# A change to a kernel

A Trainium2 kernel in raw Bass. Each change is traced through the code before it is run; then its result is given, and at the end why.

## The inputs

From the reference program:

~~~python
kernel_name = 'mk_xattn_ffn_d1_seqx_r8_8334b7'
~~~

The reference program's inputs, by name, type and shape:

~~~text
x: float32 [32, 56, 128]
ctx_1024: float32 [32, 1500, 128]
mask_Bx1xSxS2_ik1: int32 [32, 1, 56, 1500]
L0_xattn_Wq: float32 [128, 128]
L0_xattn_bq: float32 [128]
L0_xattn_Wk: float32 [128, 128]
L0_xattn_bk: float32 [128]
L0_xattn_Wv: float32 [128, 128]
L0_xattn_bv: float32 [128]
L0_xattn_Wo: float32 [128, 128]
L0_xattn_bo: float32 [128]
L0_ffn_w1: float32 [512, 128]
L0_ffn_w2: float32 [128, 512]
~~~

## The kernel

This version passes the check below. Parts that the changes do not touch are left out, as marked.

~~~python
from contextlib import ExitStack
import concourse.bass as bass
from concourse import mybir
F32 = mybir.dt.float32
F32R = mybir.dt.float32r
BF16 = mybir.dt.bfloat16
I32 = mybir.dt.int32
ALU = mybir.AluOpType
ACT = mybir.ActivationFunctionType
AX = mybir.AxisListType
B, SQ, D = 32, 56, 128
SK = 1500
H = 16
HD = D // H
FF = 4 * D
KC = 125
NC = SK // KC
SEG = 4 * KC
NSEG = SK // SEG
RT = 4
HT = H // RT
TR = HT * HD
QH = SQ // 2
UC = HT * QH
TC = 2 * UC
ONE = QH
PAIR = 2 * SQ
NW = NC // 2
NV = H // 2
VT = 4 * HD
VH = 2 * HD
NT = B * SQ // PAIR
BIG = float(2 ** 30)
TURN = (0, 1, 2, 0)
MAGIC = 1.5 * 2 ** 23
EPS = 1e-5
RSQRT_BITS = float(0x5F3759DF)
AHEAD = {"T": 2, "K": 2, "F": 2, "V": 1, "M": 1, "R": 1, "D": -1, "sum": 2, "some": 2, "neg": 1, "own": -1}
NGRP = 4
NBANK = 3
OF_PAIR = "OHGUY"
BANKED = "TKFVMRDOHGUYXQZWB"
TAKEN_BY_DVE = "FMRQZWDBOHUY"
COUNT = {"T": 3, "K": 3, "F": 1, "V": 3, "M": 24, "R": 1, "D": 1}
def order(text):
    tokens = []
    for word in text.split():
        kind = word.rstrip("0123456789")
        n = int(word[len(kind):] or 0)
        tokens += [("M", 3 * n + u) for u in range(3)] if kind == "M" else [(kind, n)]
    return tokens
STEADY = order("""
    own s0 T0 T1 D f0 M0 T2 S1 M1 P0 V0 S2 M2 K0 sum S3 M3 M4 some P1 V1 S4 M5 F K1 S5 M6 M7 neg K2 P2 R V2
""")
def with_more(more, ahead=(-1, 0, 1, 2), base=STEADY):
    at = {order(word)[0]: order(text) for word, text in more.items()}
    out = []
    for slot in base:
        if AHEAD.get(slot[0], 0) in ahead:
            out.append(slot)
        out += at.get(slot, [])
    return out
PROJECT = {"S1": "O", "P0": "rows0", "P1": "rows1"}
FEED_FORWARD = {"f0": "H", "S1": "G", "P0": "hid0", "V0": "hid1", "S3": "hid2", "some": "hid3", "P1": "U", "S4": "Y"}
LEAD = "T0 T1 T2 sum " + " ".join(f"M{n}" for n in range(8)) + " neg R some F K0 K1 K2 V0 V1 V2"
PASS = {
    "open": order("T0 T1 T2 X0 Q0 sum some F K0 K1 K2"),
# ... lines 68 to 77 left out
PREVIOUS = {"lead": "open", "first_even": "lead", "first_odd": "first_even", "even": "odd", "odd": "even",
            "last_even": "odd", "last_odd": "last_even", "tail": "last_odd"}
NG = 4
NP = 6
FLAT = {how: [s for s in PASS[how] if s[0] in BANKED] for how in PASS}
def banks(slots):
    bank = {s: (n - len(slots)) % NBANK for n, s in enumerate(slots)}
    return bank
BANK = {how: banks(FLAT[how]) for how in PASS}
def uses(how, bank):
    return sum(b == bank for b in BANK[how].values())
def fills_before(how, i, bank):
    first = sum(uses(h, bank) for h in ("open", "lead", "first_even", "first_odd"))
    body = uses("even", bank) + uses("odd", bank)
    if how in ("even", "odd"):
        return first + (i - 1) * body + (uses("even", bank) if how == "odd" else 0)
    order = ["open", "lead", "first_even", "first_odd", None, "last_even", "last_odd", "tail"]
    return sum((B // 2 - 2) * body if h is None else uses(h, bank) for h in order[:order.index(how)])
def before(how, slot):
    bank, at = BANK[how][slot], FLAT[how].index(slot)
    here = [s for s in FLAT[how][:at] if BANK[how][s] == bank]
    if here:
        return here[-1], 0
    if how == "open":
        return None, 0
    there = PREVIOUS[how]
    return [s for s in FLAT[there] if BANK[there][s] == bank][-1], 1
def xattn_ffn(nc, x, ctx_in, mask, wq, bq, wk, bk, wv, bv, wo, bo, w1, w2, out):
    es = ExitStack()
    with es:
        def sb(name, shape, dt=F32):
            return es.enter_context(nc.sbuf_tensor(name, shape, dt))
        def sem(name):
            return es.enter_context(nc.semaphore(name))
        ident = sb("ident", [128, 128])
        ident_bf = sb("ident_bf", [128, 128], BF16)
        ones_bf = sb("ones_bf", [128, 128], BF16)
        ones_f = sb("ones_f", [128, 128])
        head_of_row = sb("head_of_row", [128, 2, HT, QH])
        own_query = sb("own_query", [128, QH])
        mask_of = sb("mask_of", [128, 2, HT, QH], F32R)
# ... lines 119 to 146 left out
        mask_sb = sb("mask_sb", [128, 2, 2, SK], I32)
        ctx_t = sb("ctx_t", [D, 2, SK])
        keys = sb("keys", [D, 2, SK])
        keys_r = sb("keys_r", [D, 2, SK], F32R)
        masked = sb("masked", [128, 2, 2, SK], F32R)
        vals = sb("vals", [KC, NC, NV, 2, VH])
        qry = sb("qry", [D, 2, TC])
        qry_r = sb("qry_r", [D, 2, TC], F32R)
        shift = sb("shift", [128, 2, 2, UC], F32R)
        mask_sum_junk = sb("mask_sum_junk", [128, 2, SEG], BF16)
        mask_sum = sb("mask_sum", [128, 2])
        some_diag = sb("some_diag", [128, 2, QH], BF16)
        q_flag = sb("q_flag", [D, SQ])
        seg_max = sb("seg_max", [UC, 2, RT, NSEG])
# ... lines 161 to 175 left out
        ps_s = es.enter_context(nc.psum_tensor("ps_s", [128, RT, 512], F32))
        ps_v = es.enter_context(nc.psum_tensor("ps_v", [128, 512], F32))
        ps_p = es.enter_context(nc.psum_tensor("ps_p", [128, NBANK, 512], F32))
# ... lines 179 to 186 left out
        mask_loaded = [sem("mask_loaded0"), sem("mask_loaded1")]
# ... lines 188 to 190 left out
        bank_full = [sem(f"bank_full{k}") for k in range(NBANK)]
        ctx_t_ready = sem("ctx_t_ready")
        keys_ready = sem("keys_ready")
        keys_rounded = sem("keys_rounded")
        vals_ready = sem("vals_ready")
        mask_biased = sem("mask_biased")
        mask_summed = sem("mask_summed")
        some_diag_ready = sem("some_diag_ready")
        q_flag_ready = sem("q_flag_ready")
        qry_ready = sem("qry_ready")
        seg_done = sem("seg_done")
        neg_max_ready = sem("neg_max_ready")
        shift_ready = sem("shift_ready")
        scores_ready = [sem("scores_ready_low"), sem("scores_ready_high")]
# ... lines 205 to 211 left out
        bo_folded = sem("bo_folded")
# ... lines 213 to 223 left out
        bo_added = sem("bo_added")
# ... lines 225 to 234 left out
        def batch(i, off=0):
            return 2 * i + off, i + off // 2, off % 2
        def later(bt, n):
            b, k, p = bt
            return b + n, k + (p + n) // 2, (p + n) % 2
        def wait(e, semaphore, value):
            if not isinstance(value, int) or value > 0:
                e.wait_ge(semaphore, value)
# ... lines 243 to 251 left out
        def pair_of(st):
            return st[1] - 1
        def number(slot, st):
            kind, n = slot
            if kind in AHEAD:
                return (st[0] + AHEAD[kind]) * COUNT[kind] + n + 1
            return pair_of(st) + 1 if kind in OF_PAIR else n + 1
        def wait_bank_free(e, slot, how, st):
            last, ago = before(how, slot)
            if last is not None:
                e.wait_ge(left_bank[last[0]], number(last, later(st, -ago)))
        def wait_bank_full(e, slot, how, st):
            k = BANK[how][slot]
            turn = FLAT[how][:FLAT[how].index(slot) + 1]
            e.wait_ge(bank_full[k], fills_before(how, st[1], k) + sum(BANK[how][s] == k for s in turn))
        def steps(e, step):
            step(batch(0, 0), "first_even")
            step(batch(0, 1), "first_odd")
            with e.Fori(1, B // 2 - 1) as i:
                step(batch(i, 0), "even")
                step(batch(i, 1), "odd")
            step(batch(B // 2 - 1, 0), "last_even")
            step(batch(B // 2 - 1, 1), "last_odd")
        block = es.enter_context(nc.Block())
        @block.sync
        def _(sp):
            def load_mask(e, p, at_mask):
                rows = mask_flat[bass.ds(at_mask, SQ * SK)].rearrange("(m i k) -> i m k", m=2, k=SK)
                for t in range(RT):
                    part, cut = mask_sb[TR * t:TR * t + QH, p], SEG * TURN[t]
                    e.dma_start(part[:, :, 0:SK - cut], rows[:, :, cut:SK]).then_inc(mask_loaded[p], 16)
                    if cut:
                        e.dma_start(part[:, :, SK - cut:SK], rows[:, :, 0:cut]).then_inc(mask_loaded[p], 16)
            def load(bt):
                b, k, p = bt
                at_ctx, at_mask = b * (SK * D), b * (SQ * SK)
                turned, taken = NSEG * (b - 1), NSEG * (b - 1)
                if not isinstance(b, int):
                    at_ctx, at_mask = sp.snap(at_ctx), sp.snap(at_mask)
                    turned, taken = sp.snap(turned), sp.snap(taken)
                wait(sp, ctx_t_ready, turned)
                src = ctx_flat[bass.ds(at_ctx, SK * D)].rearrange("(c k d) -> k c d", k=KC, d=D)
                sp.dma_start(ctx_sb[:, p], src).then_inc(ctx_loaded[p], 16)
                if isinstance(b, int) and b < 2:
                    sp.wait_ge(mask_cleared, b + 1)
                wait(sp, mask_biased, taken)
                if isinstance(b, int) and b == 2:
                    sp.wait_ge(mask_summed, 2)
                load_mask(sp, p, at_mask)
            def store(bt):
                t, rows = pair_of(bt), PAIR * D
                at, added = t * rows, t + 1
                if not isinstance(t, int):
                    at, added = sp.snap(at), sp.snap(added)
                sp.wait_ge(out_ready, added)
                src = x_flat[:, bass.ds(t * D if isinstance(t, int) else sp.snap(t * D), D)]
                sp.dma_start(out_flat[bass.ds(at, rows)].rearrange("(r d) -> r d", d=D), src).then_inc(stored, 16)
            def step(bt):
                b, k, p = bt
                loop = not isinstance(b, int)
                if loop or b + 3 < B:
                    load(later(bt, 3))
                if p == 1 and (loop or b > 1):
                    store(bt)
# ... lines 316 to 332 left out
            for t in range(2):
                for g in range(4):
                    at = VH * (4 * t + g)
                    sp.dma_start(wo_rows[VT * g:VT * g + VH, t, :], wo[at:at + VH, :]).then_inc(wo_rows_loaded, 16)
            step(batch(0, 0))
            step(batch(0, 1))
# ... lines 339 to 343 left out
            store(batch(B // 2, 1))
            sp.wait_ge(stored, 16 * NT)
        N_WQ = 2
        N_WO = 3
        N_WO_ROWS = 8
        N_MASK = RT + sum(c > 0 for c in TURN)
        @block.gpsimd
        def _(pool):
            made = 0
            def put(ins):
                nonlocal made
                made += 1
                ins.then_inc(zeroed, 1)
                pool.wait_ge(zeroed, made)
            put(pool.memset(ident[:], 0.0))
            put(pool.affine_select(out=ident[:], in_=ident[:], compare_op=ALU.not_equal, fill=1.0,
                                   base=0, pattern=[[-1, 128]], channel_multiplier=1))
            put(pool.tensor_copy(ident_bf[:], ident[:]))
            for t in range(RT):
                rows = slice(TR * t, TR * (t + 1))
                put(pool.tensor_copy(own_query[rows], ident[rows, TR * t:TR * t + QH]))
            src = own_query[:].rearrange("p (m a i) -> p m a i", m=1, a=1).to_broadcast([128, 2, HT, QH])
            put(pool.tensor_scalar(mask_of[:], src, -BIG, None, ALU.mult))
            put(pool.memset(ones_f[:], 1.0))
            pool.tensor_copy(ones_bf[:], ones_f[:]).then_inc(consts, 1)
            pool.wait_ge(consts, 1)
            put(pool.memset(head_of_row[:], 1.0))
            for t in range(RT):
# ... lines 372 to 379 left out
            for a in range(2):
                put(pool.tensor_copy(den_of_row[:].rearrange("p (g a r) -> p g a r", g=4, a=2)[:, :, a, :],
                                     ident[:].rearrange("p (g a r) -> p g a r", g=4, a=2)[:, :, 1, :]))
            pool.memset(wo_rows[:], 0.0).then_inc(halves_known, 1)
            def query(bt):
                b, k, p = bt
                pool.wait_ge(q_flag_ready, b + 1)
                for low in range(2):
                    wait(pool, scores_ready[low], 2 * NW * (b - 1))
                src = q_flag[:].rearrange("p (m a i) -> p m a i", m=2, a=1).to_broadcast([D, 2, HT, QH])
                pool.tensor_tensor(qry[:, p].rearrange("p (m a i) -> p m a i", m=2, a=HT), head_of_row[:], src,
                                   ALU.mult).then_inc(qry_ready, 1)
                pool.tensor_tensor(qry_r[:, p].rearrange("p (m a i) -> p m a i", m=2, a=HT), head_of_row[:], src,
                                   ALU.mult).then_inc(qry_ready, 1)
            def round_keys(bt, n):
                b, k, p = bt
                at = slice(n * SEG, (n + 1) * SEG)
                pool.wait_ge(keys_ready, NSEG * b + n + 1)
                pool.tensor_tensor(keys_r[:, p, at], keys[:, p, at], ones_f[:, 0:1].to_broadcast([D, SEG]),
                                   ALU.mult).then_inc(keys_rounded, 1)
            def find_masked(bt):
                b, k, p = bt
                for n in range(NSEG):
                    at = slice(n * SEG, (n + 1) * SEG)
                    if isinstance(b, int) and n == 0:
                        pool.wait_ge(mask_loaded[p], 16 * N_MASK * (k + 1))
                    pool.tensor_scalar(masked[:, p, :, at], mask_sb[:, p, :, at], 0.0, None, ALU.is_equal)\
                        .then_inc(mask_biased, 1)
            def step(bt):
                round_keys(bt, 0)
                round_keys(bt, 1)
                query(bt)
                find_masked(bt)
                round_keys(bt, 2)
            find_masked(batch(0, 0))
            query(batch(0, 0))
            for n in range(NSEG):
                round_keys(batch(0, 0), n)
            step(batch(0, 1))
            step(batch(0, 2))
            pool.wait_ge(xn_ready, NGRP)
            pool.wait_ge(bo_folded, 1)
            bo_b = bo_sb[:].rearrange("p (a d) -> p a d", a=1).to_broadcast([PAIR, NT, D])
            pool.tensor_tensor(x_rows[:], x_rows[:], bo_b, ALU.add).then_inc(bo_added, 1)
            pool.wait_ge(bo_added, 1)
            step(batch(0, 3))
            with pool.Fori(2, B // 2) as i:
# ... lines 427 to 429 left out
        def _(act):
            act.dma_start(ctx_sb[:, 0], ctx_flat[0:SK * D].rearrange("(c k d) -> k c d", k=KC, d=D))\
                .then_inc(ctx_loaded[0], 16)
            act.dma_start(wk_sb[:], wk).then_inc(wk_loaded, 16)
            act.dma_start(bk_sb[:], bk.rearrange("(p a) -> p a", a=1)).then_inc(wk_loaded, 16)
            def sum_mask(bt):
                b, k, p = bt
                act.wait_ge(mask_loaded[p], 16 * N_MASK * (k + 1))
                wait(act, some_diag_ready, b)
                for m in range(2):
                    act.activation(mask_sum_junk[:, m], mask_sb[:, p, m, 0:SEG], ACT.Abs,
                                   accum_out=mask_sum[:, m:m + 1]).then_inc(mask_summed, 1)
            def take(slot, how, st):
                kind, n = slot
                b, k, p = later(st, AHEAD.get(kind, 0))
                if kind not in "TKVXG":
                    return
                bank = ps_p[:, BANK[how][slot], :]
                wait_bank_full(act, slot, how, st)
                if kind == "T":
                    act.activation(ctx_t[:, p, n * SEG:(n + 1) * SEG], bank[:, 0:SEG], ACT.Copy)\
                        .then_inc(ctx_t_ready, 1)
                elif kind == "X":
                    if n >= 2:
                        act.wait_ge(q_copied, n - 1)
                    act.activation(xnt[:, n % 2, :], bank[:, 0:4 * PAIR], ACT.Copy).then_inc(xn_copied, 1)
                elif kind == "G":
                    act.activation(gelu, bank[0:PAIR, :], ACT.Gelu, scale=row_stat[:, 13:14]).then_inc(gelu_done, 1)
                elif kind == "K":
                    for low in range(2):
                        wait(act, scores_ready[low], 2 * (NW * (b - 2) + 2 * (n + 1)))
                    act.activation(keys[:, p, n * SEG:(n + 1) * SEG], bank[:, 0:SEG], ACT.Identity,
                                   bias=bk_sb[:, 0:1]).then_inc(keys_ready, 1)
                else:
                    wait(act, pv_done, NSEG * (b - 1) + n + 1)
                    act.activation(vals[:, 4 * n:4 * n + 4, :, 0, :].rearrange("p c v r -> p (c v) r"),
                                   bank[0:KC, :].rearrange("p (v r) -> p v r", r=VH), ACT.Copy)\
                        .then_inc(vals_ready, 1)
            def exps(bt, n):
                b, k, p = bt
                wait(act, pv_done, NSEG * b + (2 * n + 1 - NP) // NG + 1)
                at = 2 * n % NP
                for low in range(2):
                    act.wait_ge(scores_ready[low], 2 * (NW * b + n + 1))
                    src = ps_s[0:KC, 2 * low:2 * low + 2, 0:2 * TC].rearrange("p t (j x) -> p t j x", j=2)
                    dst = probs[:, at:at + 2, 2 * low:2 * low + 2, :].rearrange("p j t x -> p t j x")
                    act.activation(dst, src, ACT.Exp).then_inc(exp_done, 1)
            def sum_weights():
                act.wait_ge(ff_loaded, 32)
                act.activation(wtern[:, 0, :], w1_sb[:].rearrange("p a i -> p (a i)"), ACT.Abs,
                               accum_out=wsum[:, 0:1]).then_inc(wsum_ready, 1)
                act.activation(wtern[:, 1, :], w2_sb[:], ACT.Abs, accum_out=wsum[:, 1:2]).then_inc(wsum_ready, 1)
            def step(bt, how):
                for slot in PASS[how]:
                    kind, n = slot
                    if kind in ("S", "f"):
                        exps(bt, n)
                    elif kind == "sum":
                        sum_mask(later(bt, 2))
                    elif kind == "abs":
                        sum_weights()
                    elif kind in BANKED:
                        take(slot, how, bt)
# ... lines 493 to 498 left out
        def _(pe):
            pe.wait_ge(consts, 1)
            def fill(slot, how, st):
# ... lines 502 to 536 left out
                if kind == "K":
                    pe.wait_ge(ctx_t_ready, NSEG * b + n + 1)
                if kind == "F":
                    pe.wait_ge(some_diag_ready, b + 1)
                if kind == "R":
# ... lines 542 to 557 left out
                elif kind == "R":
# ... lines 559 to 589 left out
                else:
                    for a in range(FF // D):
                        mm = pe.matmul(bank[0:PAIR, 0:D], hid_t[:, a, :], w2t[:, a, :],
                                       start=(a == 0), stop=(a == FF // D - 1))
                mm.then_inc(bank_full[BANK[how][slot]], 1)
            def maxima(how, st, units):
                b, k, p = later(st, AHEAD["M"])
                if units[0] == 0:
                    pe.wait_ge(qry_ready, 2 * (b + 1))
                for s in range(NSEG):
                    if 2 * RT * s in units:
                        pe.wait_ge(keys_rounded, NSEG * b + s + 1)
                        pe.wait_ge(mask_biased, NSEG * (b + 1))
                for n in units:
                    wait_bank_free(pe, ("M", n), how, st)
                for first in (True, False):
                    for n in units:
                        (s, m), t = divmod(n // RT, 2), n % RT
                        bank = ps_p[0:UC, BANK[how]["M", n], 0:SEG]
                        rows = slice(TR * t, TR * (t + 1)) if first else slice(TR * t, TR * t + QH)
                        if first:
                            pe.matmul(bank, qry_r[rows, p, UC * m:UC * (m + 1)],
                                      keys_r[rows, p, s * SEG:(s + 1) * SEG], start=True, stop=False)
                        else:
                            at = (s - TURN[t]) % NSEG * SEG
                            pe.matmul(bank, mask_of[rows, m].rearrange("p a i -> p (a i)"),
                                      masked[rows, p, m, at:at + SEG], start=False, stop=True)\
                                .then_inc(bank_full[BANK[how]["M", n]], 1)
            def open_scores(bt, n):
                b, k, p = bt
                wait(pe, exp_done, 2 * (NW * b + n))
                for j in range(2):
                    for t in range(RT):
                        rows, at = slice(TR * t, TR * (t + 1)), (2 * n + j) * KC
                        pe.matmul(ps_s[0:KC, t, TC * j:TC * (j + 1)], keys[rows, p, at:at + KC], qry[rows, p, :],
                                  start=(j == 0), stop=False, skip_group_check=True)
            def close_scores(bt, n):
                b, k, p = bt
                if n == 0:
                    pe.wait_ge(shift_ready, b + 1)
                for j in range(2):
                    for m in range(2):
                        for t in range(RT):
                            rows, at = slice(TR * t, TR * t + ONE + 1), ((2 * n + j) * KC - TURN[t] * SEG) % SK
                            mm = pe.matmul(ps_s[0:KC, t, TC * j + UC * m:TC * j + UC * (m + 1)],
                                           masked[rows, p, m, at:at + KC], shift[rows, p, m, :],
                                           start=False, stop=(j == 1 and m == 1), skip_group_check=True)
                            if j == 1 and m == 1:
                                mm.then_inc(scores_ready[t // 2], 1)
            def values(bt, n):
                b, k, p = bt
                if n == 0:
                    wait(pe, pv_taken, b)
                pe.wait_ge(vals_ready, NSEG * b + n + 1)
                pe.wait_ge(exp_done, 2 * NW * b + NG * (n + 1))
                for c in range(NG * n, NG * (n + 1)):
                    for t in range(NV):
                        r, col = 32 * (t % 4), PAIR * (t // 4)
                        src = probs[:, c % NP, t // 2].rearrange("p (m x) -> p m x", m=2)
                        src = src[:, :, SQ * (t % 2):SQ * (t % 2 + 1)]
                        mm = pe.matmul(ps_v[r:r + VT, col:col + PAIR].rearrange("p (m x) -> p m x", m=2), vals[:, c, t].rearrange("p a r -> p (a r)"), src,
                                       start=(c == 0 and t < 4), stop=(c == NC - 1), skip_group_check=True)
                mm.then_inc(pv_done, 1)
            def step(bt, how):
                for slot in PASS[how]:
                    kind, n = slot
                    if kind == "S":
                        open_scores(bt, n)
                        close_scores(bt, n)
                    elif kind == "s":
                        open_scores(bt, n)
                    elif kind == "f":
                        close_scores(bt, n)
                    elif kind == "M":
                        if n % 3 == 0:
                            maxima(how, bt, range(n, n + 3))
                    elif kind == "P":
                        values(bt, n)
                    elif kind in BANKED:
                        fill(slot, how, bt)
# ... lines 670 to 674 left out
        def _(dve):
            def chain(semaphore, passed):
                count = 0
                def link(*linked):
                    nonlocal count
                    for ins in linked:
                        ins.then_inc(semaphore, 1)
                    count += len(linked)
                    dve.wait_ge(semaphore, passed + count)
                return link
# ... lines 685 to 699 left out
            def norm_group(g):
                dve.wait_ge(x_loaded[min(g, 1)], 16)
                if g > 1:
                    dve.wait_ge(xn_copied, g - 1)
                statistics(chain(group_step, 20 * g), x_rows[:, 4 * g:4 * g + 4, :], xn_stat[:], 4)
                for r in range(4):
                    ins = dve.tensor_scalar(xn[:, g % 2, r, :], x_rows[:, 4 * g + r, :], xn_stat[:, 6, r:r + 1],
                                            xn_stat[:, 11, r:r + 1], ALU.subtract, ALU.mult)
                ins.then_inc(xn_ready, 1)
            def quantise_rows(st, part):
                t = pair_of(st)
                rs = row_stat[:].rearrange("p (s a) -> p s a", a=1)
                if isinstance(t, int):
                    src = x_rows[:, t:t + 1, :]
                else:
                    src = x_flat[:, bass.ds(t * D, D)].rearrange("p (t d) -> p t d", t=1)
                if part == 0:
                    dve.wait_ge(x1_ready, t + 1)
                    dve.memset(row_stat[:, 12:13], 0.0)
                    statistics(chain(row_step, 20 * t), src, rs, 1, room=row_stat[:, 12:13])
                    return
                link = chain(row_step, 20 * t + 14)
                link(dve.tensor_scalar(row_n[:, 0, :], src[:, 0, :], row_stat[:, 6:7], row_stat[:, 11:12],
                                       ALU.subtract, ALU.mult))
                link(dve.tensor_reduce(row_stat[:, 12:13], row_n[:, 0, :], AX.X, ALU.max, apply_absolute_value=True))
                link(dve.tensor_scalar(row_stat[:, 12:13], row_stat[:, 12:13], EPS, None, ALU.max))
                dve.tensor_scalar(row_stat[:, 13:14], row_stat[:, 12:13], wscale[0:PAIR, 0:1], 1.0 / 127.0,
                                  ALU.mult, ALU.mult)
                link(dve.reciprocal(row_stat[:, 14:15], row_stat[:, 12:13]))
                link(dve.tensor_scalar(row_stat[:, 15:16], row_stat[:, 14:15], 127.0, None, ALU.mult))
                link(dve.tensor_scalar(row_scaled[:], row_n[:, 0, :], row_stat[:, 15:16], None, ALU.mult))
                dve.tensor_scalar(row_q[:], row_scaled[:], MAGIC, MAGIC, ALU.add, ALU.subtract)\
                    .then_inc(row_q_ready, 1)
            hid_done = 0
            def quantise_hidden(st, part):
# ... lines 735 to 739 left out
                def link(ins):
                    nonlocal hid_done
                    hid_done += 1
                    ins.then_inc(hid_step, 1)
                    dve.wait_ge(hid_step, 5 * t + hid_done)
# ... lines 745 to 754 left out
                else:
                    dve.tensor_scalar(hid_q[:], hid_scaled, MAGIC, None, ALU.subtract).then_inc(hid_q_ready, 1)
            def find_some(bt):
                b, k, p = bt
                dve.wait_ge(mask_summed, 2 * (b + 1))
                for m in range(2):
                    ins = dve.tensor_scalar(some_diag[:, m, :], own_query[:], mask_sum[:, m:m + 1], 0.5,
                                            ALU.mult, ALU.is_gt)
                ins.then_inc(some_diag_ready, 1)
            def take(slot, how, st):
                kind, n = slot
# ... lines 766 to 768 left out
                if kind == "F":
                    wait_bank_full(dve, slot, how, st)
                    wait(dve, qry_ready, 2 * b)
                    dve.scalar_tensor_tensor(out=q_flag[:], in0=bank[:, 0:SQ], scalar=1.0,
                                             in1=q_all[:, bass.ds(b * SQ, SQ)], op0=ALU.min, op1=ALU.mult)\
                        .then_inc(q_flag_ready, 1)
                elif kind == "M":
                    (s, m), t = divmod(n // RT, 2), n % RT
                    wait_bank_full(dve, slot, how, st)
                    dve.tensor_reduce(seg_max[:, m, t, s:s + 1], bank[0:UC, 0:SEG], AX.X, ALU.max)\
                        .then_inc(seg_done, 1)
                elif kind == "R":
                    wait_bank_full(dve, slot, how, st)
                    for low in range(2):
                        wait(dve, scores_ready[low], 2 * NW * (b - 1))
                    dve.tensor_tensor(shift[:, p].rearrange("p m x -> p (m x)"), bank[:, 0:TC],
                                      mask_of[:].rearrange("p m a i -> p (m a i)").bitcast(F32), ALU.add)\
                        .then_inc(shift_ready, 1)
                elif kind == "Q":
                    wait_bank_full(dve, slot, how, st)
                    dve.tensor_scalar(q_all[:, n * 4 * PAIR:(n + 1) * 4 * PAIR], bank[:, 0:4 * PAIR],
                                      bq_sb[:, 0:1], float(HD) ** -0.5, ALU.add, ALU.mult).then_inc(q_copied, 1)
                elif kind == "Z":
                    wait_bank_full(dve, slot, how, st)
# ... lines 793 to 839 left out
            def turn_max(bt):
                b, k, p = bt
                dve.wait_ge(seg_done, COUNT["M"] * (b + 1))
                dve.tensor_reduce(neg_max[:, :, :, ONE], seg_max[:], AX.X, ALU.max, negate=True).then_inc(neg_max_ready, 1)
            def own_values(bt):
                b, k, p = bt
                half = [ps_v[:, 0:2 * PAIR].rearrange("p (t m j i) -> p t m j i", t=2, m=2, j=2)[:, :, :, j, :] for j in range(2)]
                own = pv_own[:].rearrange("p t (m i) -> p t m i", m=2)
                dve.wait_ge(pv_done, NSEG * (b + 1))
                wait(dve, attn_ready, b)
                dve.tensor_scalar(own, half[0], own_half[:, 0:1], None, ALU.mult).then_inc(pv_half, 1)
                dve.wait_ge(pv_half, b + 1)
                dve.scalar_tensor_tensor(out=own, in0=half[1], scalar=own_half[:, 1:2], in1=own,
                                         op0=ALU.mult, op1=ALU.add).then_inc(pv_taken, 1)
            def step(st, how):
                for slot in PASS[how]:
                    kind, n = slot
                    if kind == "own":
                        own_values(later(st, -1))
                    elif kind == "some":
                        find_some(later(st, 2))
                    elif kind == "neg":
                        turn_max(later(st, 1))
                    elif kind == "rows":
                        quantise_rows(st, n)
                    elif kind == "hid":
                        quantise_hidden(st, n)
                    elif kind == "norm":
                        norm_group(n)
                    elif kind in TAKEN_BY_DVE:
                        take(slot, how, st)
            for p in range(2):
                dve.memset(mask_sb[:, p], 0).then_inc(mask_cleared, 1)
            dve.memset(neg_max[:], 0.0)
            norm_group(0)
# ... lines 875 to 888 left out
_INS = ["x", "ctx_1024", "mask_Bx1xSxS2_ik1", "L0_xattn_Wq", "L0_xattn_bq", "L0_xattn_Wk", "L0_xattn_bk",
        "L0_xattn_Wv", "L0_xattn_bv", "L0_xattn_Wo", "L0_xattn_bo", "L0_ffn_w1", "L0_ffn_w2"]
_OUTS = [((B, SQ, D), "float32")]
def kernel(**inputs):
# ... lines 893 to 898 left out
    for name in _INS:
        a = _np.ascontiguousarray(inputs[name])
        arrays[f"in_{name}_dram"] = a
        args.append(nc.dram_tensor(f"in_{name}_dram", a.shape, _mybir.dt.from_np(a.dtype), kind="ExternalInput").ap())
    for i, (shape, dtype) in enumerate(_OUTS):
        dt = _mybir.dt.from_np(_np.dtype(dtype))
        args.append(nc.dram_tensor(f"out_{i}_dram", shape, dt, kind="ExternalOutput").ap())
# ... lines 906 to 910 left out
~~~

## The check

Each version is built for the chip and then run in the instruction-level simulator with its race detector on. The run must end, and the outputs must be finite and agree with the reference within bounds. A version can fail by a data race, a semaphore race, a deadlock, NaN or inf, wrong values, a read of memory that it has not written, or a refusal by the build. The simulator fills memory that was never written with NaN and refuses most reads of bytes that still belong to an earlier tile.

## Change 1, to the kernel above

~~~diff
--- before.py
+++ after.py
@@ -24,6 +24,7 @@
 UC = HT * QH
 TC = 2 * UC
 ONE = QH
+HR = 64
 PAIR = 2 * SQ
 NW = NC // 2
 NV = H // 2
@@ -31,11 +32,10 @@
 VH = 2 * HD
 NT = B * SQ // PAIR
 BIG = float(2 ** 30)
-TURN = (0, 1, 2, 0)
 MAGIC = 1.5 * 2 ** 23
 EPS = 1e-5
 RSQRT_BITS = float(0x5F3759DF)
-AHEAD = {"T": 2, "K": 2, "F": 2, "V": 1, "M": 1, "R": 1, "D": -1, "sum": 2, "some": 2, "neg": 1, "own": -1}
+AHEAD = {"T": 2, "K": 2, "F": 2, "V": 1, "M": 1, "R": 1, "D": -1, "sum": 2, "some": 2, "neg": 1, "own": -1, "bias": 2}
 NGRP = 4
 NBANK = 3
 OF_PAIR = "OHGUY"
@@ -46,11 +46,11 @@
     tokens = []
     for word in text.split():
         kind = word.rstrip("0123456789")
-        n = int(word[len(kind):] or 0)
-        tokens += [("M", 3 * n + u) for u in range(3)] if kind == "M" else [(kind, n)]
+        tokens.append((kind, int(word[len(kind):] or 0)))
     return tokens
 STEADY = order("""
-    own s0 T0 T1 D f0 M0 T2 S1 M1 P0 V0 S2 M2 K0 sum S3 M3 M4 some P1 V1 S4 M5 F K1 S5 M6 M7 neg K2 P2 R V2
+    own s0 T0 M0 T1 M1 D f0 M2 T2 M3 S1 M4 M5 P0 V0 M6 S2 M7 K0 M8 sum M9 S3 M10 some M11 P1 M12 V1 M13 S4
+    M14 F M15 K1 M16 M17 S5 M18 M19 M20 K2 M21 M22 M23 neg bias P2 R V2
 """)
 def with_more(more, ahead=(-1, 0, 1, 2), base=STEADY):
     at = {order(word)[0]: order(text) for word, text in more.items()}
@@ -62,9 +62,9 @@
     return out
 PROJECT = {"S1": "O", "P0": "rows0", "P1": "rows1"}
 FEED_FORWARD = {"f0": "H", "S1": "G", "P0": "hid0", "V0": "hid1", "S3": "hid2", "some": "hid3", "P1": "U", "S4": "Y"}
-LEAD = "T0 T1 T2 sum " + " ".join(f"M{n}" for n in range(8)) + " neg R some F K0 K1 K2 V0 V1 V2"
+LEAD = "T0 T1 T2 sum " + " ".join(f"M{n}" for n in range(24)) + " neg R some F K0 K1 K2 V0 V1 V2 bias"
 PASS = {
-    "open": order("T0 T1 T2 X0 Q0 sum some F K0 K1 K2"),
+    "open": order("T0 T1 T2 X0 Q0 sum some F K0 K1 K2 bias"),
     "lead": order(LEAD),
     "first_even": with_more({"s0": "norm1", "S1": "X1 norm2", "S2": "Q1", "S3": "abs", "S4": "B", "K1": "X2", "S5": "Q2",
                              "V2": "Z"}, ahead=(0, 1, 2)),
@@ -114,8 +114,9 @@
         ones_bf = sb("ones_bf", [128, 128], BF16)
         ones_f = sb("ones_f", [128, 128])
         head_of_row = sb("head_of_row", [128, 2, HT, QH])
-        own_query = sb("own_query", [128, QH])
-        mask_of = sb("mask_of", [128, 2, HT, QH], F32R)
+        own_row = sb("own_row", [128, QH])
+        own_query = sb("own_query", [128, 2, QH])
+        mask_of = sb("mask_of", [128, 2, HT, QH])
         wq_sb = sb("wq_sb", [D, D])
         bq_sb = sb("bq_sb", [D, 1])
         wk_sb = sb("wk_sb", [D, D])
@@ -147,14 +148,14 @@
         mask_sb = sb("mask_sb", [128, 2, 2, SK], I32)
         ctx_t = sb("ctx_t", [D, 2, SK])
         keys = sb("keys", [D, 2, SK])
-        keys_r = sb("keys_r", [D, 2, SK], F32R)
-        masked = sb("masked", [128, 2, 2, SK], F32R)
+        keys_mask = sb("keys_mask", [128, 2, 2, SK], F32R)
+        rest_mask = sb("rest_mask", [128, 2, SK], F32R)
         vals = sb("vals", [KC, NC, NV, 2, VH])
         qry = sb("qry", [D, 2, TC])
-        qry_r = sb("qry_r", [D, 2, TC], F32R)
+        qry_mask = sb("qry_mask", [128, 2, 2, 2 * TC], F32R)
         shift = sb("shift", [128, 2, 2, UC], F32R)
-        mask_sum_junk = sb("mask_sum_junk", [128, 2, SEG], BF16)
-        mask_sum = sb("mask_sum", [128, 2])
+        mask_sum_junk = sb("mask_sum_junk", [128, SK], BF16)
+        mask_sum = sb("mask_sum", [128, 1])
         some_diag = sb("some_diag", [128, 2, QH], BF16)
         q_flag = sb("q_flag", [D, SQ])
         seg_max = sb("seg_max", [UC, 2, RT, NSEG])
@@ -194,10 +195,12 @@
         keys_rounded = sem("keys_rounded")
         vals_ready = sem("vals_ready")
         mask_biased = sem("mask_biased")
+        rest_masked = sem("rest_masked")
         mask_summed = sem("mask_summed")
         some_diag_ready = sem("some_diag_ready")
         q_flag_ready = sem("q_flag_ready")
         qry_ready = sem("qry_ready")
+        qry_mask_ready = sem("qry_mask_ready")
         seg_done = sem("seg_done")
         neg_max_ready = sem("neg_max_ready")
         shift_ready = sem("shift_ready")
@@ -278,25 +281,28 @@
             def load_mask(e, p, at_mask):
                 rows = mask_flat[bass.ds(at_mask, SQ * SK)].rearrange("(m i k) -> i m k", m=2, k=SK)
                 for t in range(RT):
-                    part, cut = mask_sb[TR * t:TR * t + QH, p], SEG * TURN[t]
-                    e.dma_start(part[:, :, 0:SK - cut], rows[:, :, cut:SK]).then_inc(mask_loaded[p], 16)
-                    if cut:
-                        e.dma_start(part[:, :, SK - cut:SK], rows[:, :, 0:cut]).then_inc(mask_loaded[p], 16)
+                    part = mask_sb[TR * t:TR * t + QH, p]
+                    if t % 2 == 0:
+                        e.dma_start(part, rows).then_inc(mask_loaded[p], 16)
+                    else:
+                        for slot in range(2):
+                            e.dma_start(part[:, slot], rows[:, 1 - slot]).then_inc(mask_loaded[p], 16)
             def load(bt):
                 b, k, p = bt
                 at_ctx, at_mask = b * (SK * D), b * (SQ * SK)
-                turned, taken = NSEG * (b - 1), NSEG * (b - 1)
+                turned, taken, passed = NSEG * (b - 1), 2 * (b - 1), b - 1
                 if not isinstance(b, int):
                     at_ctx, at_mask = sp.snap(at_ctx), sp.snap(at_mask)
-                    turned, taken = sp.snap(turned), sp.snap(taken)
+                    turned, taken, passed = sp.snap(turned), sp.snap(taken), sp.snap(passed)
                 wait(sp, ctx_t_ready, turned)
                 src = ctx_flat[bass.ds(at_ctx, SK * D)].rearrange("(c k d) -> k c d", k=KC, d=D)
                 sp.dma_start(ctx_sb[:, p], src).then_inc(ctx_loaded[p], 16)
                 if isinstance(b, int) and b < 2:
                     sp.wait_ge(mask_cleared, b + 1)
                 wait(sp, mask_biased, taken)
+                wait(sp, rest_masked, passed)
                 if isinstance(b, int) and b == 2:
-                    sp.wait_ge(mask_summed, 2)
+                    sp.wait_ge(mask_summed, 1)
                 load_mask(sp, p, at_mask)
             def store(bt):
                 t, rows = pair_of(bt), PAIR * D
@@ -346,7 +352,7 @@
         N_WQ = 2
         N_WO = 3
         N_WO_ROWS = 8
-        N_MASK = RT + sum(c > 0 for c in TURN)
+        N_MASK = RT + RT // 2
         @block.gpsimd
         def _(pool):
             made = 0
@@ -359,10 +365,12 @@
             put(pool.affine_select(out=ident[:], in_=ident[:], compare_op=ALU.not_equal, fill=1.0,
                                    base=0, pattern=[[-1, 128]], channel_multiplier=1))
             put(pool.tensor_copy(ident_bf[:], ident[:]))
+            put(pool.memset(own_query[:], 0.0))
             for t in range(RT):
                 rows = slice(TR * t, TR * (t + 1))
-                put(pool.tensor_copy(own_query[rows], ident[rows, TR * t:TR * t + QH]))
-            src = own_query[:].rearrange("p (m a i) -> p m a i", m=1, a=1).to_broadcast([128, 2, HT, QH])
+                put(pool.tensor_copy(own_row[rows], ident[rows, TR * t:TR * t + QH]))
+                put(pool.tensor_copy(own_query[rows, t % 2], own_row[rows]))
+            src = own_row[:].rearrange("p (m a i) -> p m a i", m=1, a=1).to_broadcast([128, 2, HT, QH])
             put(pool.tensor_scalar(mask_of[:], src, -BIG, None, ALU.mult))
             put(pool.memset(ones_f[:], 1.0))
             pool.tensor_copy(ones_bf[:], ones_f[:]).then_inc(consts, 1)
@@ -381,45 +389,66 @@
                 put(pool.tensor_copy(den_of_row[:].rearrange("p (g a r) -> p g a r", g=4, a=2)[:, :, a, :],
                                      ident[:].rearrange("p (g a r) -> p g a r", g=4, a=2)[:, :, 1, :]))
             pool.memset(wo_rows[:], 0.0).then_inc(halves_known, 1)
+            put(pool.memset(qry_mask[:].bitcast(F32), 0.0))
+            src = own_query[:].rearrange("p m (a i) -> p m a i", a=1).to_broadcast([128, 2, HT, QH])
+            for p in range(2):
+                for h in range(2):
+                    rows = slice(HR * (1 - h), HR * (2 - h))
+                    for a in range(2):
+                        dst = qry_mask[rows, p, h, TC * a:TC * (a + 1)].rearrange("p (m a i) -> p m a i", m=2, a=HT)
+                        put(pool.tensor_tensor(dst, src[rows], mask_of[rows], ALU.mult))
+            def spread(part, rows):
+                src = q_flag[rows].rearrange("p (m a i) -> p m a i", m=2, a=1).to_broadcast([rows.stop - rows.start, 2, HT, QH])
+                return pool.tensor_tensor(part.rearrange("p (m a i) -> p m a i", m=2, a=HT), head_of_row[rows], src,
+                                          ALU.mult)
+            def query_of_maxima(bt):
+                b, k, p = bt
+                wait(pool, keys_rounded, 2 * NSEG * b)
+                pool.wait_ge(q_flag_ready, b + 1)
+                wait(pool, seg_done, COUNT["M"] * (b - 1))
+                for t in range(RT):
+                    if t:
+                        pool.wait_ge(qry_mask_ready, RT * b + t)
+                    rows = slice(TR * t, TR * (t + 1))
+                    spread(qry_mask[rows, p, t // 2, TC * (t % 2):TC * (t % 2 + 1)], rows).then_inc(qry_mask_ready, 1)
             def query(bt):
                 b, k, p = bt
-                pool.wait_ge(q_flag_ready, b + 1)
+                pool.wait_ge(keys_rounded, 2 * (NSEG * b + 2))
                 for low in range(2):
                     wait(pool, scores_ready[low], 2 * NW * (b - 1))
-                src = q_flag[:].rearrange("p (m a i) -> p m a i", m=2, a=1).to_broadcast([D, 2, HT, QH])
-                pool.tensor_tensor(qry[:, p].rearrange("p (m a i) -> p m a i", m=2, a=HT), head_of_row[:], src,
-                                   ALU.mult).then_inc(qry_ready, 1)
-                pool.tensor_tensor(qry_r[:, p].rearrange("p (m a i) -> p m a i", m=2, a=HT), head_of_row[:], src,
-                                   ALU.mult).then_inc(qry_ready, 1)
+                spread(qry[:, p], slice(0, D)).then_inc(qry_ready, 1)
             def round_keys(bt, n):
                 b, k, p = bt
                 at = slice(n * SEG, (n + 1) * SEG)
                 pool.wait_ge(keys_ready, NSEG * b + n + 1)
-                pool.tensor_tensor(keys_r[:, p, at], keys[:, p, at], ones_f[:, 0:1].to_broadcast([D, SEG]),
-                                   ALU.mult).then_inc(keys_rounded, 1)
-            def find_masked(bt):
-                b, k, p = bt
-                for n in range(NSEG):
-                    at = slice(n * SEG, (n + 1) * SEG)
-                    if isinstance(b, int) and n == 0:
-                        pool.wait_ge(mask_loaded[p], 16 * N_MASK * (k + 1))
-                    pool.tensor_scalar(masked[:, p, :, at], mask_sb[:, p, :, at], 0.0, None, ALU.is_equal)\
-                        .then_inc(mask_biased, 1)
+                if n == 0:
+                    pool.wait_ge(qry_mask_ready, RT * (b + 1))
+                if n == 2:
+                    pool.wait_ge(rest_masked, b + 1)
+                for h in range(2):
+                    if h or n == 1:
+                        pool.wait_ge(keys_rounded, 2 * (NSEG * b + n) + h)
+                    rows = slice(HR * h, HR * (h + 1))
+                    pool.tensor_tensor(keys_mask[rows, p, h, at], keys[rows, p, at],
+                                       ones_f[rows, 0:1].to_broadcast([HR, SEG]), ALU.mult).then_inc(keys_rounded, 1)
+            def find_rest(bt):
+                b, k, p = bt
+                pool.tensor_scalar(rest_mask[:, p, :], mask_sb[:, p, 1, :], 0.0, None, ALU.is_equal)\
+                    .then_inc(rest_masked, 1)
             def step(bt):
+                query_of_maxima(bt)
                 round_keys(bt, 0)
                 round_keys(bt, 1)
                 query(bt)
-                find_masked(bt)
+                find_rest(bt)
                 round_keys(bt, 2)
-            find_masked(batch(0, 0))
-            query(batch(0, 0))
-            for n in range(NSEG):
-                round_keys(batch(0, 0), n)
+            step(batch(0, 0))
             step(batch(0, 1))
             step(batch(0, 2))
             pool.wait_ge(xn_ready, NGRP)
             pool.wait_ge(bo_folded, 1)
             bo_b = bo_sb[:].rearrange("p (a d) -> p a d", a=1).to_broadcast([PAIR, NT, D])
+            pool.wait_ge(keys_rounded, 2 * NSEG * 3)
             pool.tensor_tensor(x_rows[:], x_rows[:], bo_b, ALU.add).then_inc(bo_added, 1)
             pool.wait_ge(bo_added, 1)
             step(batch(0, 3))
@@ -436,9 +465,7 @@
                 b, k, p = bt
                 act.wait_ge(mask_loaded[p], 16 * N_MASK * (k + 1))
                 wait(act, some_diag_ready, b)
-                for m in range(2):
-                    act.activation(mask_sum_junk[:, m], mask_sb[:, p, m, 0:SEG], ACT.Abs,
-                                   accum_out=mask_sum[:, m:m + 1]).then_inc(mask_summed, 1)
+                act.activation(mask_sum_junk[:], mask_sb[:, p, 0, :], ACT.Abs, accum_out=mask_sum[:]).then_inc(mask_summed, 1)
             def take(slot, how, st):
                 kind, n = slot
                 b, k, p = later(st, AHEAD.get(kind, 0))
@@ -538,6 +565,11 @@
                     pe.wait_ge(ctx_t_ready, NSEG * b + n + 1)
                 if kind == "F":
                     pe.wait_ge(some_diag_ready, b + 1)
+                if kind == "M" and n == 0:
+                    pe.wait_ge(qry_mask_ready, RT * (b + 1))
+                    pe.wait_ge(mask_biased, 2 * (b + 1))
+                if kind == "M" and n % (2 * RT) == 0:
+                    pe.wait_ge(keys_rounded, 2 * (NSEG * b + n // (2 * RT) + 1))
                 if kind == "R":
                     pe.wait_ge(neg_max_ready, b + 1)
                 wait_bank_free(pe, slot, how, st)
@@ -555,6 +587,10 @@
                 elif kind == "F":
                     mm = pe.matmul(bank[:, 0:SQ], ones_bf[:], some_diag[:].rearrange("p m i -> p (m i)"),
                                    start=True, stop=True)
+                elif kind == "M":
+                    s, u = divmod(n, 2 * RT)
+                    mm = pe.matmul(bank[0:UC, 0:SEG], qry_mask[:, p, u // RT, UC * (u % RT):UC * (u % RT + 1)],
+                                   keys_mask[:, p, u // RT, s * SEG:(s + 1) * SEG], start=True, stop=True)
                 elif kind == "R":
                     for m in range(2):
                         mm = pe.transpose(bank[:, m * UC:(m + 1) * UC], neg_max[:, m].rearrange("p t r -> p (t r)"),
@@ -592,32 +628,11 @@
                         mm = pe.matmul(bank[0:PAIR, 0:D], hid_t[:, a, :], w2t[:, a, :],
                                        start=(a == 0), stop=(a == FF // D - 1))
                 mm.then_inc(bank_full[BANK[how][slot]], 1)
-            def maxima(how, st, units):
-                b, k, p = later(st, AHEAD["M"])
-                if units[0] == 0:
-                    pe.wait_ge(qry_ready, 2 * (b + 1))
-                for s in range(NSEG):
-                    if 2 * RT * s in units:
-                        pe.wait_ge(keys_rounded, NSEG * b + s + 1)
-                        pe.wait_ge(mask_biased, NSEG * (b + 1))
-                for n in units:
-                    wait_bank_free(pe, ("M", n), how, st)
-                for first in (True, False):
-                    for n in units:
-                        (s, m), t = divmod(n // RT, 2), n % RT
-                        bank = ps_p[0:UC, BANK[how]["M", n], 0:SEG]
-                        rows = slice(TR * t, TR * (t + 1)) if first else slice(TR * t, TR * t + QH)
-                        if first:
-                            pe.matmul(bank, qry_r[rows, p, UC * m:UC * (m + 1)],
-                                      keys_r[rows, p, s * SEG:(s + 1) * SEG], start=True, stop=False)
-                        else:
-                            at = (s - TURN[t]) % NSEG * SEG
-                            pe.matmul(bank, mask_of[rows, m].rearrange("p a i -> p (a i)"),
-                                      masked[rows, p, m, at:at + SEG], start=False, stop=True)\
-                                .then_inc(bank_full[BANK[how]["M", n]], 1)
             def open_scores(bt, n):
                 b, k, p = bt
                 wait(pe, exp_done, 2 * (NW * b + n))
+                if n == 0:
+                    pe.wait_ge(qry_ready, b + 1)
                 for j in range(2):
                     for t in range(RT):
                         rows, at = slice(TR * t, TR * (t + 1)), (2 * n + j) * KC
@@ -627,12 +642,15 @@
                 b, k, p = bt
                 if n == 0:
                     pe.wait_ge(shift_ready, b + 1)
+                    pe.wait_ge(rest_masked, b + 1)
                 for j in range(2):
                     for m in range(2):
                         for t in range(RT):
-                            rows, at = slice(TR * t, TR * t + ONE + 1), ((2 * n + j) * KC - TURN[t] * SEG) % SK
+                            rows, at = slice(TR * t, TR * t + ONE + 1), (2 * n + j) * KC
+                            slot = (t + m) % 2
+                            src = rest_mask[rows, p] if slot else keys_mask[rows, p, 1 - t // 2]
                             mm = pe.matmul(ps_s[0:KC, t, TC * j + UC * m:TC * j + UC * (m + 1)],
-                                           masked[rows, p, m, at:at + KC], shift[rows, p, m, :],
+                                           src[:, at:at + KC], shift[rows, p, slot, :],
                                            start=False, stop=(j == 1 and m == 1), skip_group_check=True)
                             if j == 1 and m == 1:
                                 mm.then_inc(scores_ready[t // 2], 1)
@@ -660,9 +678,6 @@
                         open_scores(bt, n)
                     elif kind == "f":
                         close_scores(bt, n)
-                    elif kind == "M":
-                        if n % 3 == 0:
-                            maxima(how, bt, range(n, n + 3))
                     elif kind == "P":
                         values(bt, n)
                     elif kind in BANKED:
@@ -756,11 +771,18 @@
                     dve.tensor_scalar(hid_q[:], hid_scaled, MAGIC, None, ALU.subtract).then_inc(hid_q_ready, 1)
             def find_some(bt):
                 b, k, p = bt
-                dve.wait_ge(mask_summed, 2 * (b + 1))
-                for m in range(2):
-                    ins = dve.tensor_scalar(some_diag[:, m, :], own_query[:], mask_sum[:, m:m + 1], 0.5,
-                                            ALU.mult, ALU.is_gt)
+                dve.wait_ge(mask_summed, b + 1)
+                ins = dve.tensor_scalar(some_diag[:], own_query[:], mask_sum[:, 0:1], 0.5, ALU.mult, ALU.is_gt)
                 ins.then_inc(some_diag_ready, 1)
+            def bias_mask(bt):
+                b, k, p = bt
+                dve.wait_ge(mask_loaded[p], 16 * N_MASK * (k + 1))
+                for low in range(2):
+                    wait(dve, scores_ready[low], 2 * NW * (b - 1))
+                for h in range(2):
+                    rows = slice(HR * (1 - h), HR * (2 - h))
+                    dve.tensor_scalar(keys_mask[rows, p, h, :], mask_sb[rows, p, 0, :], 0.0, None, ALU.is_equal)\
+                        .then_inc(mask_biased, 1)
             def take(slot, how, st):
                 kind, n = slot
                 b, k, p = later(st, AHEAD.get(kind, 0))
@@ -768,21 +790,23 @@
                 bank = ps_p[:, BANK[how][slot], :]
                 if kind == "F":
                     wait_bank_full(dve, slot, how, st)
-                    wait(dve, qry_ready, 2 * b)
+                    wait(dve, qry_ready, b)
+                    wait(dve, qry_mask_ready, RT * b)
                     dve.scalar_tensor_tensor(out=q_flag[:], in0=bank[:, 0:SQ], scalar=1.0,
                                              in1=q_all[:, bass.ds(b * SQ, SQ)], op0=ALU.min, op1=ALU.mult)\
                         .then_inc(q_flag_ready, 1)
                 elif kind == "M":
-                    (s, m), t = divmod(n // RT, 2), n % RT
-                    wait_bank_full(dve, slot, how, st)
-                    dve.tensor_reduce(seg_max[:, m, t, s:s + 1], bank[0:UC, 0:SEG], AX.X, ALU.max)\
+                    s, u = divmod(n, 2 * RT)
+                    t, m = divmod(u, 2)
+                    wait_bank_full(dve, slot, how, st)
+                    dve.tensor_reduce(seg_max[:, (t + m) % 2, t, s:s + 1], bank[0:UC, 0:SEG], AX.X, ALU.max)\
                         .then_inc(seg_done, 1)
                 elif kind == "R":
                     wait_bank_full(dve, slot, how, st)
                     for low in range(2):
                         wait(dve, scores_ready[low], 2 * NW * (b - 1))
                     dve.tensor_tensor(shift[:, p].rearrange("p m x -> p (m x)"), bank[:, 0:TC],
-                                      mask_of[:].rearrange("p m a i -> p (m a i)").bitcast(F32), ALU.add)\
+                                      mask_of[:].rearrange("p m a i -> p (m a i)"), ALU.add)\
                         .then_inc(shift_ready, 1)
                 elif kind == "Q":
                     wait_bank_full(dve, slot, how, st)
@@ -860,6 +884,8 @@
                         find_some(later(st, 2))
                     elif kind == "neg":
                         turn_max(later(st, 1))
+                    elif kind == "bias":
+                        bias_mask(later(st, 2))
                     elif kind == "rows":
                         quantise_rows(st, n)
                     elif kind == "hid":
~~~

### Trace

1. The hunks, in order.
- `HR = 64` added, `TURN` removed, `AHEAD["bias"] = 2`.
- `order` stops tripling M; STEADY and LEAD list M0..M23; `bias` joins open, LEAD, STEADY.
- Buffers: `own_row`, `own_query` [128,2,QH], `mask_of` now F32; `keys_mask`, `rest_mask`, `qry_mask` (F32R) replace `keys_r`, `masked`, `qry_r`; `mask_sum` [128,1].
- New semaphores `rest_masked`, `qry_mask_ready`.
- `load_mask`: one DMA for even t, two swapped for odd t; `load` waits 2(b-1), b-1, and `mask_summed` 1; `N_MASK` = 6.
- Pool: constants of `qry_mask`; `spread`, `query_of_maxima`, `query`, `round_keys`, `find_rest`; new step order.
- ACT `sum_mask`: one activation over slot 0.
- PE: M moves into `fill` as one matmul; `maxima` removed; new waits in `open_scores`, `close_scores`.
- DVE: `find_some`, `bias_mask`, F waits, M index, R without bitcast.

2. Counts. DMAs per mask: 1+2+1+2 = 6 = `RT + RT // 2`. Per batch: `mask_biased` 2, `rest_masked` 1, `mask_summed` 1, `qry_mask_ready` 4, `qry_ready` 1, `keys_rounded` 6. Load of b=2 waits `mask_biased` 2, `rest_masked` 1: batch 0's readers of parity 0. For b=31: 60 and 30, batch 29's readers. F for b=5 waits `qry_ready` 5, `qry_mask_ready` 20: batch 4's reads of `q_flag`. M16 for b=0 waits `keys_rounded` 6. All counts agree.

3. Layout. TR=32, QH=28, UC=112, TC=224. For u=2 (t=1, m=0, h=0): columns 224..336 of `qry_mask[:, p, 0]`; rows 32..63 hold tile 1's queries, rows 0..31 hold zero from the memset. Constants on rows 64..127: `own_query * mask_of`; tile 2 is nonzero at m=0, tile 3 at m=1. Slot 0 of tile 2 holds half 0, of tile 3 half 1, so m=0 picks half 0 flags. In `close_scores`, t=1, m=1 gives slot 0, `keys_mask[32:61, p, 1]`, written by `bias_mask` h=1 (rows 0..63) from tile 1's slot 0, half 1. t=1, m=0 gives slot 1, `rest_mask`, half 0. `seg_max[:, (t+m)%2, t]` matches `shift[rows, p, slot]`. Row ONE=28 of each tile stays 0 from the `mask_sb` memset, so its flag is 1; in M it meets `own_row` zero. The arithmetic is consistent.

4. Is the first read of `mask_sb` in `find_rest` ordered after its DMA? The removed `find_masked` carried `pool.wait_ge(mask_loaded[p], ...)` for integer b; `find_rest` has no wait. Earlier in the step Pool passes `pool.wait_ge(q_flag_ready, b + 1)`. That increment follows F's bank, F follows `some_diag_ready` b+1, which follows `mask_summed` b+1, which follows `act.wait_ge(mask_loaded[p], 16 * N_MASK * (k + 1))`. The chain closes it for every b.

5. Overwrite of `rest_mask[:, p]` and the flag half of `keys_mask`: last readers are `close_scores` of batch b-2. `query` waits `scores_ready[low]` ≥ 12(b-1) just before `find_rest`; each low gets 2 increments per n, 12 per batch. `bias_mask` makes the same wait. M matmuls of b-2 precede those score matmuls, and the Trainium skill, "PSUM — Partial Sum Buffer", states that matmuls complete in program order.

6. Overwrite of the key half by `round_keys`: readers are M(b-2). `query_of_maxima` waits `seg_done` ≥ 24(b-1), which covers M of batches 0..b-2. `close_scores` reads h=`1 - t // 2` on rows outside `HR*h..`, so it does not touch key rows. DVE and Pool write disjoint partitions of each h.

7. Deadlock? Open: DVE F(0), then `bias_mask(0)` with waits ≤ 0 skipped; Pool step 0 needs only `q_flag_ready` 1 and `keys_ready` 1..3. Lead: M0 needs `qry_mask_ready` 4, `mask_biased` 2, both from open. Steady pass b: M0 of b+1 needs `mask_biased` 2(b+2), given at the end of pass b-1. `bias` for b+2 needs `scores_ready` 12(b+1), met at S5, earlier in the pass. `query_of_maxima(b+2)` needs `seg_done` 24(b+1), met in pass b-1. `round_keys(b+2, 2)` follows K2 in pass b and is first needed at M16 of pass b+1. Load b+2 needs batch b's `bias` and `find_rest`, both from pass b-2. No cycle appears. The other PASS entries and parts of `fill` and `take` are left out.

8. Pool neighbours. `find_rest` directly follows `query` with no wait, but they share no bytes. The constants write `qry_mask` under `put`, each waited. `find_some` reads `own_query`, written before `consts`; the DVE order runs through PE's `consts` wait only if DVE's earlier work depends on PE. In open, Q0's `wait_bank_full` comes before `some`, which closes it.

9. Self-waits: `qry_mask_ready` `RT*b+t` and `keys_rounded` `2*(NSEG*b+n)+h` each follow exactly that many increments from Pool alone. SP's `mask_loaded[p]` waits use full multiples 96(k+1), and the next load on p waits for the readers. ACT's read of batch b-2 before load b≥3: `rest_masked` b-1 follows `q_flag_ready` b-1, hence `mask_summed`.

10. Space. Bytes per partition: removed `keys_r` 12000, `masked` 24000, `qry_r` 1792, junk 2000; added `keys_mask` 24000, `rest_mask` 12000, `qry_mask` 2·2·448·4 = 7168, junk 3000, `own_row` 112, `own_query` +112. Net about +6.6 KB; the total cannot be formed.

11. Operand legality.
- `pool.memset(qry_mask[:].bitcast(F32), 0.0)` writes an F32R tensor as F32, and those zero bytes (for example rows 0..31, columns 224..448, h=0) are never rewritten and are read by the M matmul as F32R. Every other producer of an F32R matmul operand writes with an F32R output. The Trainium skill, "DMA: Bandwidth & Descriptors", treats a float32r destination as a cast, so F32R is a distinct rounded format; whether the build accepts an F32 writer feeding an F32R matmul, the Trainium skill does not say. The question stays open.
- `dve.tensor_scalar(some_diag[:], own_query[:], mask_sum[:, 0:1], ...)`: shapes [128,2,28] agree; all start at partition 0.
- `bias_mask`: input and output start on the same partition, 64 or 0, 64 long.
- Pool `tensor_tensor` inputs in `spread`, `round_keys` and the constants share `rows`, so start partitions match. `src[rows]` slices a broadcast pattern on dim 0 only.
- M matmul: K=128, M=112, N=500 ≤ 512, one bank, `start=True`, so stale bits play no part. With a single full-row matmul the row-tile bank hazard of `maxima` goes away.
- `close_scores`: both operands start at 32t, both F32R; each t has its own `ps_s` bank.

12. `sum_mask` now sums all 1500 keys of slot 0; `own_query` routes half t%2, so F counts each query from two tiles and `min` with 1.0 clips it. Previously all three segments were covered by TURN; coverage is unchanged.

13. Weighing. No race, count mismatch or cycle follows from the printed lines. Open risks are both build refusals: the F32 memset feeding an F32R matmul, and 6.6 KB of growth. Neither is established. The riskiest new access is the unwaited read of `mask_sb` in `find_rest`, closed by `pool.wait_ge(q_flag_ready, b + 1)`. The forecast is a pass, with refusal by the build the likeliest alternative.

Verdict before the run: it passes the check (chance of passing: 60 in 100).

### Result

The version passed the check.

## Why change 1 passed

A near version failed with a data race:

~~~text
RaceCondition: Serialization hazard (Pool instruction with Q7 core 0 reading SBUF partitions 64-79 then Pool instruction with Q7 core 4 reading SBUF partitions 64-79): the earlier instruction is Pool instruction #80 and engine Pool is only synchronized with Pool instructions through #79 when the current instruction issues; two Q7 cores both reading, or both writing, the same 16 SBUF partitions at the same time can corrupt data and hang the Pool engine (seen on trn2 hardware). Make the Pool engine wait for the earlier instruction's completion before it issues the current one.
Earlier instruction:
[cut]
~~~

From that version to this one:

~~~diff
--- before.py
+++ after.py
@@ -449,4 +449,5 @@
             pool.wait_ge(bo_folded, 1)
             bo_b = bo_sb[:].rearrange("p (a d) -> p a d", a=1).to_broadcast([PAIR, NT, D])
+            pool.wait_ge(keys_rounded, 2 * NSEG * 3)
             pool.tensor_tensor(x_rows[:], x_rows[:], bo_b, ALU.add).then_inc(bo_added, 1)
             pool.wait_ge(bo_added, 1)
~~~

The most fragile place is the Pool queue. The change splits `round_keys` into halves, and h=1 starts at partition 64. After `step(batch(0, 2))` comes the `x_rows` add over 112 partitions from 0.

The rule comes from the message: two Q7 cores must not both read, or both write, the same 16 partitions at once, even where the bytes differ. The earlier instruction, #80 with core 0 on partitions 64-79, is the last h=1 `round_keys` of batch 2, and the later, with core 4, is the add: the next `query_of_maxima` already waits for `keys_rounded` 18, so the add is the only Pool instruction that the added line newly holds. The wait before h=1 is 2·(3·2+2)+1 = 17, which fits "through #79". `pool.wait_ge(keys_rounded, 2 * NSEG * 3)` = 18 covers all six increments of each of batches 0 to 2. `xn_ready` is raised by DVE and the line that raises `bo_folded` is left out, and the failed run shows they do not order the pair.

Before the change the add also followed `round_keys`, but that instruction covered all 128 partitions from 0, so each core kept its own partitions.

The Trainium skill, "GPSIMD Engine Reference", warns that consecutive Pool instructions are no barrier between cores. On the chip: not run.

The trace in hindsight. One statement is false: step 9 speaks of SP's `mask_loaded[p]` waits, but in the printed code ACT waits on it in `sum_mask` and DVE in `bias_mask`, while SP only issues the loads that raise it; the multiple 96(k+1) is right. Steps 2, 4 to 7 and 9 carried the pass, but the line that the near version lacked went untraced: step 1 omits `pool.wait_ge(keys_rounded, 2 * NSEG * 3)`, and step 8 never sets `round_keys` beside the `x_rows` add. Step 8 closes `query` and `find_rest` on "share no bytes", which is not the message's test; both span 128 partitions from 0. Step 9 counts the Pool self-waits without finding their purpose. Step 7 rested on left-out `PASS` entries, and step 10 could not form a total. The result settles that the build accepts the F32 memset of `qry_mask` and the 6.6 KB of growth; it settles nothing about the chip.

To carry over. When a change makes Pool instructions start at a partition other than 0, compare each with its Pool neighbours, old ones included. Where their partitions overlap but their start partitions differ, look for a completion wait between them even if they share no bytes.
